# A change to a kernel

A Trainium2 kernel in raw Bass. Each change is traced through the code before it is run; then its result is given, and at the end why.

## The inputs

From the reference program:

~~~python
kernel_name = 'mk_prb_d1_jaxref_r8_0dc7c0'
_drawn_inputs = setup_inputs
def setup_inputs(seed: int=0):
    np.random.seed(seed)
    _w = jnp.asarray
    def _L0_attn_setup():
        import jax, jax.numpy as jnp
        import numpy as np
        HEADS = 16
        DIM_HEAD = 64
        RMS_EPS = 1e-12
        key = jax.random.key(seed)
        k1, k2, k3 = jax.random.split(key, 3)
        b, n, dim = (2, 256, 128)
        dim_inner = HEADS * DIM_HEAD
        x = jax.random.normal(k1, (b, n, dim), dtype=jnp.float32)
        gamma = jnp.ones((dim,), dtype=jnp.float32)
        w_qkv = jax.random.normal(k2, (dim, 3 * dim_inner), dtype=jnp.float32) * dim ** (-0.5)
        w_out = jax.random.normal(k3, (dim_inner, dim), dtype=jnp.float32) * dim_inner ** (-0.5)
        return {'x': x, 'gamma': gamma, 'w_qkv': w_qkv, 'w_out': w_out}
    _L0_attn_in = _L0_attn_setup()
    def _L0_ffn_setup():
        import jax, jax.numpy as jnp
        import numpy as np
        B, S, D, F, E = (2, 256, 128, 512, 8)
        LN_EPS = 1e-05
        def _layer_norm(x, gamma, beta):
            mu = jnp.mean(x, axis=-1, keepdims=True)
            var = jnp.mean(jnp.square(x - mu), axis=-1, keepdims=True)
            return (x - mu) * jax.lax.rsqrt(var + LN_EPS) * gamma + beta
        key = jax.random.key(seed)
        ks = jax.random.split(key, 8)
        def xavier(k, shape):
            fan_in, fan_out = (shape[-1], shape[-2])
            a = jnp.sqrt(6.0 / (fan_in + fan_out))
            return jax.random.uniform(k, shape, jnp.float32, -a, a)
        return {'tgt': jax.random.normal(ks[0], (B, S, D), jnp.float32), 'Wr': xavier(ks[1], (E, D)), 'br': jnp.zeros((E,), jnp.float32), 'W1': xavier(ks[2], (E, F, D)), 'b1': jnp.zeros((E, F), jnp.float32), 'W2': xavier(ks[3], (E, D, F)), 'b2': jnp.zeros((E, D), jnp.float32), 'gamma': jnp.ones((D,), jnp.float32), 'beta': jnp.zeros((D,), jnp.float32)}
    _L0_ffn_in = _L0_ffn_setup()
    _d = {'L0_attn_x': _L0_attn_in['x'], 'L0_attn_gamma': _L0_attn_in['gamma'], 'L0_attn_w_qkv': _L0_attn_in['w_qkv'], 'L0_attn_w_out': _L0_attn_in['w_out'], 'L0_ffn_Wr': _L0_ffn_in['Wr'], 'L0_ffn_br': _L0_ffn_in['br'], 'L0_ffn_W1': _L0_ffn_in['W1'], 'L0_ffn_b1': _L0_ffn_in['b1'], 'L0_ffn_W2': _L0_ffn_in['W2'], 'L0_ffn_b2': _L0_ffn_in['b2'], 'L0_ffn_gamma': _L0_ffn_in['gamma'], 'L0_ffn_beta': _L0_ffn_in['beta']}
    _x0 = _d['L0_attn_x']
    _d['L0_attn_x'] = jax.random.normal(jax.random.fold_in(jax.random.key(seed), 1), (4, 1024, 128), dtype=_x0.dtype)
    del _x0
    return _d
def setup_inputs(seed=0):
    import zlib
    import numpy as np
    out = dict(_drawn_inputs(seed))
    spreads = {'L0_attn_gamma': (1.0, 0.2),
     'L0_ffn_br': (0.0, 0.1),
     'L0_ffn_b1': (0.0, 0.1),
     'L0_ffn_b2': (0.0, 0.1),
     'L0_ffn_gamma': (1.0, 0.2),
     'L0_ffn_beta': (0.0, 0.1)}
    factors = {}
    for name, (base, spread) in spreads.items():
        noise = np.random.default_rng([zlib.crc32(name.encode()), seed]).standard_normal(out[name].shape)
        drawn = base * np.exp(spread * noise) if base else spread * noise
        out[name] = jnp.asarray(drawn.astype(out[name].dtype))
    for name, factor in factors.items():
        out[name] = (out[name] * factor).astype(out[name].dtype)
    return out
~~~

## The kernel

This version passes the check below. Parts that the changes do not touch are left out, as marked.

~~~python
from contextlib import ExitStack
import concourse.bass as bass
from concourse import mybir
ALU = mybir.AluOpType
ACT = mybir.ActivationFunctionType
AX_X = mybir.AxisListType.X
AX_XY = mybir.AxisListType.XY
F32 = mybir.dt.float32
F32R = mybir.dt.float32r
BF16 = mybir.dt.bfloat16
I32 = mybir.dt.int32
U32 = mybir.dt.uint32
P = 128
BANK = 512
# ... lines 15 to 19 left out
def attention_and_experts(nc, x, attn_gamma, w_qkv, w_out, w_router, b_router,
                          w1, b1, w2, b2, ffn_gamma, ffn_beta, out):
    BATCH, SEQ, D = x.shape
    EXPERTS, FF, _ = w1.shape
    HEAD = 64
    HEADS = w_out.shape[0] // HEAD
    PAIRS = HEADS // 2
    TILES = SEQ // P
    ALL_TILES = BATCH * TILES
    GROUP = BANK // P
    FT = FF // P
    SCALE = float(HEAD) ** -0.5
# ... lines 32 to 34 left out
    with ExitStack() as whole:
        def sb(ctx, name, shape, dt=F32):
            return ctx.enter_context(nc.sbuf_tensor(name, shape, dt))
        def ps(ctx, name, shape, dt=F32):
            return ctx.enter_context(nc.psum_tensor(name, shape, dt))
        def sem(name):
            return whole.enter_context(nc.semaphore(name))
        acc = sb(whole, "acc", [P, ALL_TILES, D])
        nT = sb(whole, "nT", [P, ALL_TILES * P])
        nT_hi = sb(whole, "nT_hi", [P, ALL_TILES * P], F32R)
        nT_lo = sb(whole, "nT_lo", [P, ALL_TILES * P], F32R)
        ident = sb(whole, "ident", [P, P])
# ... lines 47 to 50 left out
        wqk_hi = sb(whole, "wqk_hi", [P, 2, P], F32R)
        wqk_lo = sb(whole, "wqk_lo", [P, 2, P], F32R)
# ... lines 53 to 55 left out
        weights = sb(whole, "weights", [P, 2, ALL_TILES])
        CUT = [0, 12, ALL_TILES]
        REGIONS = len(CUT) - 1
        RT = [CUT[r + 1] - CUT[r] for r in range(REGIONS)]
        MOST = max(RT)
        REGION = [2 * n + EXPERTS - 1 for n in RT]
        FIRST_TILE = [sum(REGION[:r]) for r in range(REGIONS + 1)]
        SORTED = FIRST_TILE[REGIONS]
        ZERO_TILES = 6
        ZERO_CUT = [0, -(-REGION[0] // ZERO_TILES), SORTED // ZERO_TILES]
        assert SORTED % ZERO_TILES == 0
        sorted_x = nc.dram_tensor("sorted_x", [SORTED * P, D], F32).ap()
        sorted_y = nc.dram_tensor("sorted_y", [SORTED * P, D], F32).ap()
        x_loaded = [sem(f"x_loaded{i}") for i in range(BATCH)]
        w1_loaded = [sem(f"w1_loaded{i}") for i in range(2)]
        w2_loaded = sem("w2_loaded")
# ... lines 72 to 77 stand in the diff
        scale_ready = sem("scale_ready")
        nrm_ready = sem("nrm_ready")
        turned = sem("turned")
        act_read = sem("act_read")
        bank_free = [sem(f"bank_free{i}") for i in range(4)]
# ... lines 83 to 85 left out
        chosen_ready = sem("chosen_ready")
        counted = sem("counted")
        slots_ready = sem("slots_ready")
        scattered = [sem(f"scattered{i}") for i in range(REGIONS)]
        rows_loaded = [sem(f"rows_loaded{i}") for i in range(2)]
        rows_turned = sem("rows_turned")
        rows_hi = sem("rows_hi")
        rows_split = sem("rows_split")
# ... lines 94 to 103 left out
        def rsqrt_step(dve, n, v, y, t):
            if n == 0:
                return dve.tensor_scalar(t.bitcast(I32), v.bitcast(I32), 1, None, ALU.logical_shift_right)
            if n == 1:
                return dve.tensor_scalar(y.bitcast(I32), t.bitcast(I32), -1.0, float(0x5F3759DF), ALU.mult, ALU.add)
            if (n - 2) % 3 == 0:
                return dve.tensor_tensor(t, y, y, ALU.mult)
            if (n - 2) % 3 == 1:
                return dve.scalar_tensor_tensor(out=t, in0=t, scalar=-0.5, in1=v, op0=ALU.mult, op1=ALU.mult)
            return dve.scalar_tensor_tensor(out=y, in0=t, scalar=1.5, in1=y, op0=ALU.add, op1=ALU.mult)
# ... lines 114 to 117 left out
        def w_hi(act, hp):
            act.wait_ge(qkv_loaded, hp * 16 + 16)
            act.activation(wqk_hi[:], w_raw[:, 0:2], ACT.Copy).then_inc(wqk_hi_done, 1)
        def w_lo(dve, hp):
            dve.wait_ge(wqk_hi_done, hp + 1)
            dve.tensor_tensor(wqk_lo[:], w_raw[:, 0:2], wqk_hi[:].bitcast(F32),
                              ALU.subtract).then_inc(wqk_split, 1)
        with ExitStack() as ph1:
# ... lines 126 to 129 left out
            xn = sb(ph1, "xn", [P, ALL_TILES, D])
            nrm = sb(ph1, "nrm", [P, 2, TILES, D])
# ... lines 132 to 143 left out
            agamma = sb(ph1, "agamma", [P, 1])
            ones = sb(ph1, "ones", [P, P])
            earlier = sb(ph1, "earlier", [P, P])
            before = sb(ph1, "before", [P, EXPERTS, EXPERTS])
# ... lines 148 to 151 left out
            stats = sb(ph1, "stats", [P, MOST, 6])
            moments = sb(ph1, "moments", [P, MOST, 2])
            var2 = sb(ph1, "var2", [P, 2, MOST])
            root = sb(ph1, "root", [P, 2, MOST])
            tmp = sb(ph1, "tmp", [P, 2, MOST])
            nscale = sb(ph1, "nscale", [P, ALL_TILES])
            xnT = sb(ph1, "xnT", [P, 2, BANK])
            first_wins = sb(ph1, "first_wins", [P, EXPERTS])
            logit = [sb(ph1, f"logit{n}", [P, MOST, EXPERTS]) for n in range(2)]
            best = sb(ph1, "best", [P, 2, MOST])
            tied = sb(ph1, "tied", [P, MOST, EXPERTS])
            winner = sb(ph1, "winner", [P, MOST])
            chosen = sb(ph1, "chosen", [P, MOST, EXPERTS])
            pick = [sb(ph1, f"pick{r}", [P, 2, RT[r], EXPERTS]) for r in range(REGIONS)]
            prod = [sb(ph1, f"prod{r}", [P, 2, RT[r], EXPERTS]) for r in range(REGIONS)]
            two_f = [sb(ph1, f"two_f{r}", [P, 2, RT[r]]) for r in range(REGIONS)]
            gap = [sb(ph1, f"gap{r}", [P, RT[r]]) for r in range(REGIONS)]
            second = [sb(ph1, f"second{r}", [P, RT[r]]) for r in range(REGIONS)]
            upto = [sb(ph1, f"upto{r}", [P, EXPERTS, RT[r]]) for r in range(REGIONS)]
            totals = [sb(ph1, f"totals{r}", [P, EXPERTS, RT[r]]) for r in range(REGIONS)]
# ... lines 172 to 176 left out
            slot = sb(ph1, "slot", [P, MOST, EXPERTS])
            past = sb(ph1, "past", [P, max(REGION), EXPERTS])
            expert_f = sb(ph1, "expert_f", [P, max(REGION)])
            tile_expert = sb(ph1, "tile_expert", [P, SORTED], I32)
            rowsT_hi = sb(ph1, "rowsT_hi", [P, 2, P], F32R)
            rowsT_lo = sb(ph1, "rowsT_lo", [P, 2, P], F32R)
            rows = w2_raw[:, 0:2].rearrange("p a b -> p (a b)")[:, 0:2 * LOAD * D].rearrange(
                "p (i q d) -> p i q d", i=2, q=LOAD)
            hidden = w1_raw[:, 0:2 * FT].rearrange("p (i f) d -> p i (f d)", i=2)
            hiddenT = w1_raw[:, 2 * FT:4 * FT].rearrange("p (i f) d -> p i f d", i=2)
# ... lines 187 to 211 stand in the diff
            def has(j, i, tile):
                return i is not None or 0 <= j + tile < SORTED
            def expert_of(eng, tile):
                return eng.value_load(tile_expert[0:1, bass.ds(tile, 1)], min_val=0, max_val=EXPERTS - 1)
            def times(k, i, ring):
                return k // ring
            with nc.Block() as block:
                @block.sync
                def _(sp):
                    for b in range(BATCH):
                        sp.dma_start(acc[:, b * TILES:(b + 1) * TILES],
                                     x_tiles[:, b * TILES:(b + 1) * TILES]).then_inc(x_loaded[b], 16)
                    qkv_weights(sp, 0)
                    sp.wait_ge(set_up, 1)
# ... lines 226 to 231 left out
                    sp.wait_ge(turned, at_unit[("w2", 1)] + 1)
                    for m, (a, b, r) in enumerate(LOADS):
                        if a == FIRST_TILE[r]:
                            sp.wait_ge(scattered[r], 16 * 2 * RT[r])
# ... lines 236 to 239 left out
                def _(pool):
                    pool.memset(zeros[:], 0.0).then_inc(set_up, 1)
                    pool.memset(ident[:], 1.0)
# ... lines 243 to 248 left out
                    pool.memset(before[:], 1.0).then_inc(set_up, 1)
                    pool.wait_ge(set_up, 2)
# ... lines 251 to 253 left out
                    pool.affine_select(out=ident[:], in_=ident[:], pattern=[[1, P]], compare_op=ALU.is_equal,
                                       fill=0.0, base=0, channel_multiplier=-1).then_inc(set_up, 1)
                    pool.affine_select(out=earlier[:], in_=earlier[:], pattern=[[1, P]], compare_op=ALU.is_gt,
                                       fill=0.0, base=0, channel_multiplier=-1).then_inc(set_up, 1)
                    pool.affine_select(out=before[:], in_=before[:], pattern=[[1, EXPERTS], [-1, EXPERTS]],
                                       compare_op=ALU.is_gt, fill=0.0, base=0,
                                       channel_multiplier=0).then_inc(set_up, 1)
                    pool.tensor_copy(tile_no[:], tile_no_int[:]).then_inc(set_up, 1)
                    for r in range(REGIONS):
                        for i in range(r + 1):
                            pool.wait_ge(zeroed[i], 16 * (ZERO_CUT[i + 1] - ZERO_CUT[i]))
                        pool.wait_ge(slots_ready, r + 1)
                        for t in range(CUT[r], CUT[r + 1]):
                            for n in range(2):
                                pool.indirect_dma_start(
# ... lines 269 to 277 stand in the diff
                    w1_src = w1.rearrange("e (f p) d -> p (e f) d", p=P)
                    with nc.allow_non_contiguous_dma(reason="one column of gamma"):
                        act.dma_start(agamma[:], attn_gamma.rearrange("(p a) -> p a", a=1)).then_inc(small_loaded, 16)
                    act.dma_start(wr_raw[:], w_router).then_inc(small_loaded, 16)
# ... lines 282 to 285 left out
                        act.dma_start(w1_raw[:, i * half:(i + 1) * half],
                                      w1_src[:, i * half:(i + 1) * half]).then_inc(w1_loaded[i], 16)
                    act.dma_start(w2_raw[:], w2.rearrange("e d f -> d e f")).then_inc(w2_loaded, 16)
                    act.dma_start(b2_all[:], b2.partition_broadcast(P)).then_inc(b2_loaded, 16)
# ... lines 290 to 297 stand in the diff
                        ins.then_inc(nrm_ready, 1)
                    def evacuate(u):
                        kind, n = units[u]
                        src = bank[u % 4]
                        act.wait_ge(turned, u + 1)
                        cols = slice(n * BANK, (n + 1) * BANK)
                        if kind == "w1":
                            act.activation(w1T_hi[:, n], src[:], ACT.Copy).then_inc(act_read, 1)
                        elif kind == "n":
                            act.activation(nT[:, cols], src[:], ACT.Copy, scale=agamma[:, 0:1])
                            act.activation(nT_hi[:, cols], src[:], ACT.Copy,
                                           scale=agamma[:, 0:1]).then_inc(bank_free[u % 4], 1)
                        elif kind == "wr":
                            act.activation(wrT[:], src[:, 0:EXPERTS], ACT.Copy).then_inc(bank_free[u % 4], 1)
                        elif kind == "xn":
                            if n >= 2:
                                act.wait_ge(logits_done, n - 1)
                            act.activation(xnT[:, n % 2], src[:], ACT.Copy).then_inc(bank_free[u % 4], 1)
                        elif kind == "w2":
                            act.activation(w2T[:, n].rearrange("p f d -> p (f d)"), src[:],
                                           ACT.Copy).then_inc(bank_free[u % 4], 1)
                        elif kind == "b1":
                            act.activation(b1T[:], src[:, 0:EXPERTS * FT], ACT.Copy).then_inc(bank_free[u % 4], 1)
# ... lines 321 to 324 left out
                    for u in range(len(units)):
                        if units[u] == ("w1", 0):
                            normed(0)
                        if units[u] == ("w2", 0):
# ... lines 329 to 341 stand in the diff
                        if has(j, i, 1):
                            rows_to_hi(j + 1, k + 1)
                        if has(j, i, -1):
# ... lines 345 to 348 left out
                                                     bias=b1T[:, bass.ds(e * FT + f, 1)])
                            ins.then_inc(relu_done, 1)
                        if has(j, i, -3):
# ... lines 352 to 361 stand in the diff
                @block.vector
                def _(dve):
                    steps = [0]
                    def then(ins):
                        steps[0] += 1
                        ins.then_inc(dve_step, 1)
                        dve.wait_ge(dve_step, steps[0])
                    dve.sem_inc(rows_turned, LOAD + 1)
                    dve.sem_inc(expert_copied, 4)
                    for n in range(RESULTS):
                        dve.sem_inc(expert_stored[n], 16)
                    def statistics(r):
                        for t in range(RT[r]):
                            if t == 0 or (CUT[r] + t) % TILES == 0:
                                dve.wait_ge(x_loaded[(CUT[r] + t) // TILES], 16)
                            ins = dve.bn_stats(stats[:, t], acc[:, CUT[r] + t])
                        then(ins)
                        for t in range(RT[r]):
                            ins = dve.bn_aggr(moments[:, t], stats[:, t])
                        then(ins)
                    def layernorm(r):
                        n = RT[r]
                        tiles = slice(CUT[r], CUT[r + 1])
                        var, y, t = var2[:, :, 0:n], root[:, :, 0:n], tmp[:, :, 0:n]
                        dve.tensor_scalar(mean[:, tiles], moments[:, 0:n, 0], 1.0, None, ALU.mult)
                        dve.tensor_scalar(var[:, 0], moments[:, 0:n, 1], LN_EPS, None, ALU.add)
                        then(dve.tensor_scalar(var[:, 1], moments[:, 0:n, 1], float(D), TINY, ALU.mult, ALU.max))
                        for step in range(RSQRT_STEPS):
                            then(rsqrt_step(dve, step, var, y, t))
                        then(dve.tensor_scalar(rstd[:, tiles], y[:, 0], 1.0, None, ALU.mult))
                        for g in range(CUT[r] // GROUP, CUT[r + 1] // GROUP):
                            for i in range(g * GROUP, (g + 1) * GROUP):
                                ins = dve.tensor_scalar(xn[:, i], acc[:, i], mean[:, i:i + 1], rstd[:, i:i + 1],
                                                        ALU.subtract, ALU.mult)
                            ins.then_inc(xn_ready, 1)
                        then(dve.tensor_tensor(t[:, 0], y[:, 1], var[:, 1], ALU.mult))
                        then(dve.tensor_tensor(t[:, 0], t[:, 0], y[:, 0], ALU.mult))
                        then(dve.tensor_scalar(t[:, 0], t[:, 0], RMS_EPS, None, ALU.max))
                        then(dve.reciprocal(t[:, 1], t[:, 0]))
                        dve.tensor_scalar(nscale[:, tiles], t[:, 1], float(D) ** 0.5, None,
                                          ALU.mult).then_inc(scale_ready, 1)
                    def lower(e):
                        u = at_unit[("w1", e)]
                        dve.wait_ge(act_read, w1_units.index(u) + 1)
                        dve.tensor_tensor(w1T_lo[:, e], bank[u % 4][:], w1T_hi[:, e].bitcast(F32),
                                          ALU.subtract).then_inc(bank_free[u % 4], 1)
                    def router(r):
# ... lines 409 to 412 left out
                        dve.wait_ge(logits_done, CUT[r + 1] // GROUP)
                        then(dve.tensor_tensor(bias, lbank[:, 0:n], br_all[:].unsqueeze(1).broadcast_to(over),
                                               ALU.add))
                        for place, values in ((0, bias), (1, rest)):
                            top, mine = best[:, place, 0:n], pick[r][:, place]
                            then(dve.tensor_reduce(top, values, AX_X, ALU.max))
                            then(dve.tensor_tensor(ties, values, top.unsqueeze(2).broadcast_to(over), ALU.is_equal))
                            then(dve.tensor_tensor(ties, ties, first_wins[:].unsqueeze(1).broadcast_to(over),
                                                   ALU.mult))
                            then(dve.tensor_reduce(won, ties, AX_X, ALU.max))
                            then(dve.tensor_tensor(mine, ties, won.unsqueeze(2).broadcast_to(over), ALU.is_equal))
                            if place == 0:
                                then(dve.scalar_tensor_tensor(out=rest, in0=mine, scalar=LOWEST, in1=bias,
                                                              op0=ALU.mult, op1=ALU.add))
                        dve.tensor_tensor(chosen[:, 0:n], pick[r][:, 0], pick[r][:, 1],
                                          ALU.add).then_inc(chosen_ready, 1)
                        dve.tensor_tensor(gap[r][:], best[:, 1, 0:n], best[:, 0, 0:n],
                                          ALU.subtract).then_inc(exp_asked, 1)
                    def places(r):
                        n = RT[r]
                        toks = slice(CUT[r], CUT[r + 1])
                        put, at = upto[r], slot[:, 0:n]
                        dve.wait_ge(counted, r + 1)
                        dve.tensor_copy(totals[r][:], tbank_counts(1, r).rearrange("p t e -> p e t"))
                        then(dve.tensor_copy(at, tbank_counts(0, r)))
                        then(dve.tensor_tensor_scan(put[:].rearrange("p e t -> p (e t)"),
                                                    restart[r][:].rearrange("p e t -> p (e t)"),
                                                    totals[r][:].rearrange("p e t -> p (e t)"),
                                                    0.0, ALU.mult, ALU.add))
                        then(dve.tensor_scalar(tiles_int[:], put[:, :, n - 1], 1.0 / P,
                                               (P - 1) / P - 0.5 + 0.5 / P, ALU.mult, ALU.add))
                        then(dve.tensor_copy(tiles_of[:], tiles_int[:]))
                        then(dve.tensor_tensor(small[:], before[:], tiles_of[:].unsqueeze(1).broadcast_to(
                            [P, EXPERTS, EXPERTS]), ALU.mult))
                        then(dve.tensor_reduce(base[:], small[:], AX_X, ALU.add))
                        then(dve.tensor_tensor(ends[r][:], base[:], tiles_of[:], ALU.add))
                        then(dve.tensor_scalar(base[:], base[:], float(P), float(FIRST_TILE[r] * P), ALU.mult, ALU.add))
                        then(dve.tensor_tensor(put[:], put[:], totals[r][:], ALU.subtract))
                        then(dve.tensor_tensor(put[:], put[:], base[:].unsqueeze(2).broadcast_to(
                            [P, EXPERTS, n]), ALU.add))
                        then(dve.tensor_tensor(at, at, put[:].rearrange("p e t -> p t e"), ALU.add))
                        then(dve.tensor_tensor(prod[r][:], pick[r][:], at.unsqueeze(1).broadcast_to(
# ... lines 455 to 470 stand in the diff
                        then(dve.tensor_tensor(weights[:, 1, toks], second[r][:], weights[:, 0, toks], ALU.mult))
                    statistics(0)
                    layernorm(0)
                    statistics(1)
                    dve.wait_ge(small_loaded, 16 * 4)
                    dve.wait_ge(set_up, 6)
                    router(0)
                    places(0)
# ... lines 479 to 499 stand in the diff
                        if has(j, i, 1):
                            rows_to_lo(j + 1, k + 1)
                        if has(j, i, 0):
                            dve.wait_ge(hidden_done, j + 1)
                            dve.tensor_copy(hidden[:, k % 2], bank[k % 2][:]).then_inc(hidden_copied, 1)
                        if has(j, i, -2):
                            dve.wait_ge(expert_stored[(k - 2) % RESULTS], times(k - 2, i, RESULTS) * 16 + 16)
                            dve.wait_ge(expert_out, j - 1)
# ... lines 508 to 513 stand in the diff
                    def turn(u):
                        kind, n = units[u]
                        if u >= 4:
                            pe.wait_ge(bank_free[u % 4], freed(u - 4))
                        dst = bank[u % 4]
                        if kind == "w1":
                            if n % (EXPERTS // 2) == 0:
                                pe.wait_ge(w1_loaded[n // (EXPERTS // 2)], 16)
                            for f in range(FT):
                                ins = pe.transpose(dst[:, f * P:(f + 1) * P], w1_raw[:, n * FT + f], ident[:])
                        elif kind == "w2":
                            if n == 0:
                                pe.wait_ge(w2_loaded, 16)
                            for f in range(FT):
                                ins = pe.transpose(dst[:, f * P:(f + 1) * P], w2_raw[:, n, f * P:(f + 1) * P],
                                                   ident[:])
                        elif kind == "wr":
                            ins = pe.transpose(dst[:, 0:EXPERTS], wr_raw[:], ident[0:EXPERTS, 0:EXPERTS])
                        elif kind == "b1":
                            ins = pe.transpose(dst[:, 0:EXPERTS * FT], b1_raw[:],
                                               ident[0:EXPERTS * FT, 0:EXPERTS * FT])
                        else:
                            b = n // per_batch
                            if kind == "xn":
# ... lines 538 to 540 left out
                            for q in range(GROUP):
                                t = n * GROUP + q
                                src = xn[:, t] if kind == "xn" else nrm[:, b % 2, t % TILES]
                                ins = pe.transpose(dst[:, q * P:(q + 1) * P], src, ident[:])
                        ins.then_inc(turned, 1)
                    def logits(g):
                        u = at_unit[("xn", g)]
# ... lines 548 to 554 stand in the diff
                        ins.then_inc(logits_done, 1)
                    def count(r):
                        pe.wait_ge(chosen_ready, r + 1)
                        pe.matmul(tbank_counts(0, r), earlier[:], chosen[:, 0:RT[r]], start=True, stop=True)
                        pe.matmul(tbank_counts(1, r), ones[:], chosen[:, 0:RT[r]], start=True, stop=True).then_inc(counted, 1)
                    pe.wait_ge(small_loaded, 16 * 4)
                    pe.wait_ge(set_up, 5)
# ... lines 562 to 568 stand in the diff
                        if kind == "xn" and n not in (0, GROUPS0):
                            logits(n - 1)
                        if kind == "xn" and n in (GROUPS0 - 1, ALL_GROUPS - 1):
                            logits(n)
# ... lines 573 to 578 stand in the diff
                        m, n = load_of[j]
                        if n == 0:
                            pe.wait_ge(rows_loaded[m % 2], m // 2 * 16 + 16)
# ... lines 582 to 587 stand in the diff
                            e_out = tile_experts[j - 2]
# ... lines 589 to 594 stand in the diff
                            for f in range(FT):
                                ins = pe.transpose(bank[2 + (k - 1) % 2][:, f * P:(f + 1) * P],
                                                   hidden[:, (k - 1) % 2, f * P:(f + 1) * P], ident[:])
                            ins.then_inc(hidden_turned, 1)
                        if has(j, i, 0):
                            pe.wait_ge(rows_split, j + 1)
                            w_hi = w1T_hi[:, bass.ds(e_in, 1)].rearrange("p e f -> p (e f)")
                            w_lo = w1T_lo[:, bass.ds(e_in, 1)].rearrange("p e f -> p (e f)")
                            pe.matmul(bank[k % 2][:], rowsT_hi[:, k % 2], w_hi, start=True, stop=False)
                            pe.matmul(bank[k % 2][:], rowsT_hi[:, k % 2], w_lo, start=False, stop=False)
                            pe.matmul(bank[k % 2][:], rowsT_lo[:, k % 2], w_hi, start=False,
                                      stop=True).then_inc(hidden_done, 1)
                        if has(j, i, -2):
                            pe.wait_ge(relu_done, j - 1)
                            pe.wait_ge(expert_copied, j - 3 + 4)
                            for f in range(FT):
                                ins = pe.matmul(obank[k % 2][:], hiddenT[:, (k - 2) % 2, f],
# ... lines 612 to 617 stand in the diff
        attn_consts = sem("attn_consts")
        max_scores = sem("max_scores")
        max_taken = sem("max_taken")
        misc_ready = sem("misc_ready")
# ... lines 622 to 645 left out
        with ExitStack() as ph2:
# ... lines 647 to 650 left out
            v_hi = [sb(ph2, f"v_hi{i}", [P, TILES, 2, HEAD + 1], F32R) for i in range(2)]
            v_lo = [sb(ph2, f"v_lo{i}", [P, TILES, 2, HEAD], F32R) for i in range(2)]
            RING = 6
            PROBS = 4
            probs = sb(ph2, "probs", [P, PROBS, BANK])
# ... lines 656 to 662 left out
            scale = sb(ph2, "scale", [HEAD, 2, BANK])
# ... lines 664 to 671 left out
            places = sb(ph2, "places", [P, 2 * GROUP], U32)
# ... lines 673 to 778 left out
            with nc.Block() as block:
                @block.sync
                def _(sp):
# ... lines 782 to 833 left out
                    for p in range(BATCH):
                        sp.wait_ge(y_added, n_y((PAIRS - 1) * BATCH + p, 1) + 3)
                        sp.dma_start(out_tiles[:, p * TILES:(p + 1) * TILES],
                                     acc[:, p * TILES:(p + 1) * TILES]).then_inc(stored, 16)
                    sp.wait_ge(stored, 16 * BATCH)
                @block.gpsimd
                def _(pool):
# ... lines 841 to 850 left out
                    pool.tensor_copy(ident16[:], ident[:]).then_inc(attn_consts, 1)
# ... lines 852 to 854 left out
                    for kind, g, c, _ in order:
                        if kind == "gather" and g:
# ... lines 857 to 860 left out
                            pool.sem_inc(waited, 1)
                            pool.indirect_dma_start(
                                two_y[:, n], None, sorted_y,
                                bass.IndirectOffsetOnAxis(ap=places[:, n:n + 1], axis=0)).then_inc(gathered, 16)
# ... lines 865 to 872 left out
                def _(act):
                    act.sem_inc(probs_ready, 2)
                    def project(p, n, u):
# ... lines 876 to 878 left out
                        if n < 4:
                            dst, cols = (q_a, k_a)[n // 2][i], slice(n % 2 * BANK, (n % 2 + 1) * BANK)
                            for s in range(2):
                                act.activation(dst[s][0:HEAD, cols], src[s * HEAD:(s + 1) * HEAD, :],
                                               ACT.Copy).then_inc(hi_done, 1)
                        else:
                            t = (n - 4) * GROUP
                            act.activation(v_hi[i][:, t:t + GROUP, :, 0:HEAD],
                                           src[:].rearrange("p (t s c) -> p t s c", s=2, c=HEAD),
                                           ACT.Copy).then_inc(v_hi_done, 1)
                    def shifts(g, half, u):
                        act.wait_ge(misc_ready, u + 1)
                        act.activation(shift[:, half], misc_ps[u % 2][0:GROUP, 0:P], ACT.Copy,
                                       scale=-1.0).then_inc(shift_turned, 1)
                    for kind, g, c, u in order:
                        if kind == "score":
# ... lines 895 to 899 left out
                            for p, ring in ((probs, PROBS), (p_hi, RING)):
                                ins = act.activation(p[:, n_chunk(g, c) % ring, 0:width],
                                                     score_ps[n_chunk(g, c) % 2][:, 0:width], ACT.Exp,
                                                     scale=SCALE)
# ... lines 904 to 910 left out
                        elif kind == "pv_low" and c in LAST:
# ... lines 912 to 916 left out
                            act.activation(raw[:, g % 2, half], head_ps[0:HEAD + 1, cols],
                                           ACT.Copy).then_inc(raw_out, 1)
                @block.vector
                def _(dve):
                    def project(p, n, u):
# ... lines 922 to 932 left out
                        for s in range(2):
# ... lines 934 to 936 left out
                            ins = dve.tensor_tensor(lo, src[s * HEAD:(s + 1) * HEAD, :], hi, ALU.subtract)
# ... lines 938 to 947 left out
                    def combine(hp, part):
# ... lines 949 to 957 left out
                        elif step in ("first", "second"):
# ... lines 959 to 961 left out
                            ins = dve.scalar_tensor_tensor(out=one, in0=two_y[:, n * GROUP + q],
# ... lines 963 to 976 left out
                        elif step == "gamma":
                            ins = dve.tensor_tensor(x_row[:], x_row[:], fgamma[:].unsqueeze(1).broadcast_to(
                                [P, GROUP, D]), ALU.mult)
                        elif step == "beta":
                            ins = dve.tensor_tensor(x_row[:], x_row[:], fbeta[:].unsqueeze(1).broadcast_to(
                                [P, GROUP, D]), ALU.add)
                        else:
                            toks = slice(hp * GROUP, (hp + 1) * GROUP)
                            ins = dve.tensor_tensor(acc[:, toks], acc[:, toks], x_row[:], ALU.add)
# ... lines 986 to 990 left out
                    def normalise(g, half):
# ... lines 992 to 994 left out
                        dve.tensor_tensor(heads[s * HEAD:(s + 1) * HEAD, cols], raw[0:HEAD, s, half], scale[:, half],
                                          ALU.mult).then_inc(normalised, 1)
                    def add_y(p, n, u):
                        tile0 = p % BATCH * TILES + n * GROUP
                        toks = slice(tile0, tile0 + GROUP)
# ... lines 1000 to 1002 left out
                        dve.tensor_tensor(acc[:, toks], misc_ps[u % 2][:].rearrange("p (t d) -> p t d", t=GROUP),
                                          acc[:, toks], ALU.add).then_inc(y_added, 1)
                    dve.sem_inc(pv_done, RING)
                    dve.sem_inc(y_added, 2)
# ... lines 1007 to 1025 left out
                def _(pe):
# ... lines 1027 to 1039 left out
                    def project(p, n, u):
                        toks = (p % BATCH) * SEQ
# ... lines 1042 to 1078 left out
                    def shifts(g, half, u):
                        dst = misc_bank(u)
                        pe.wait_ge(max_taken, n_max(g, HALF_MAX[half]) + 1)
                        pe.transpose(dst[0:GROUP, 0:P], row_max[:, g % 2, half * GROUP:(half + 1) * GROUP],
                                     ident[:]).then_inc(misc_ready, 1)
# ... lines 1084 to 1148 left out
def kernel(**inputs):
# ... lines 1150 to 1155 left out
    for name in _INS:
        a = _np.ascontiguousarray(inputs[name])
        arrays[f"in_{name}_dram"] = a
        args.append(nc.dram_tensor(f"in_{name}_dram", a.shape, _mybir.dt.from_np(a.dtype), kind="ExternalInput").ap())
    for i, (shape, dtype) in enumerate(_OUTS):
        dt = _mybir.dt.from_np(_np.dtype(dtype))
        args.append(nc.dram_tensor(f"out_{i}_dram", shape, dt, kind="ExternalOutput").ap())
# ... lines 1163 to 1166 left out
~~~

## The check

Each version is built for the chip and then run in the instruction-level simulator with its race detector on. The run must end, and the outputs must be finite and agree with the reference within bounds. A version can fail by a data race, a semaphore race, a deadlock, NaN or inf, wrong values, a read of memory that it has not written, or a refusal by the build. The simulator fills memory that was never written with NaN and refuses most reads of bytes that still belong to an earlier tile.

## Change 1, to the kernel above

~~~diff
--- before.py
+++ after.py
@@ -72,6 +72,10 @@
         small_loaded = sem("small_loaded")
         b2_loaded = sem("b2_loaded")
         set_up = sem("set_up")
+        experts_known = sem("experts_known")
+        spare_turned = sem("spare_turned")
+        spare_copied = sem("spare_copied")
+        nrm_scaled = sem("nrm_scaled")
         zeroed = [sem(f"zeroed{i}") for i in range(REGIONS)]
         dve_step = sem("dve_step")
         xn_ready = sem("xn_ready")
@@ -187,25 +191,40 @@
             result = sb(ph1, "result", [P, RESULTS, D])
             bank = [ps(ph1, f"bank{i}", [P, BANK]) for i in range(4)]
             obank = [ps(ph1, f"obank{i}", [P, D]) for i in range(2)]
-            lbank = ps(ph1, "lbank", [P, MOST, EXPERTS])
             tbank = ps(ph1, "tbank", [P, BANK])
-            turned_rows = [tbank[:, 0:P], lbank[:].rearrange("p t e -> p (t e)")[:, 0:P]]
-            assert 2 * MOST * EXPERTS <= BANK
+            spare = ps(ph1, "spare", [P, BANK])
+            lbank = tbank[:, 0:MOST * EXPERTS].rearrange("p (t e) -> p t e", e=EXPERTS)
+            turned_rows = [tbank[:, 0:P], tbank[:, P:2 * P]]
+            assert 3 * MOST * EXPERTS <= BANK
             per_batch = TILES // GROUP
             GROUPS0 = RT[0] // GROUP
+            EARLY = 4
             ALL_GROUPS = ALL_TILES // GROUP
             units = ([("wr", 0), ("b1", 0)] + [("xn", g) for g in range(GROUPS0)]
                      + [("w1", e) for e in range(4)] + [("w2", e) for e in range(4)]
                      + [("xn", g) for g in range(GROUPS0, ALL_GROUPS)] + [("w2", e) for e in range(4, EXPERTS)]
-                     + [("n", g) for g in range(4)] + [("w1", e) for e in range(4, EXPERTS)]
-                     + [("n", g) for g in range(4, ALL_GROUPS)])
+                     + [("w1", e) for e in range(4, EXPERTS)] + [("n", g) for g in range(EARLY)])
             at_unit = {unit: u for u, unit in enumerate(units)}
             w1_units = [u for u, (kind, _) in enumerate(units) if kind == "w1"]
             def tbank_counts(n, r):
                 w = MOST * EXPERTS
-                return tbank[:, n * w:n * w + RT[r] * EXPERTS].rearrange("p (t e) -> p t e", e=EXPERTS)
+                return tbank[:, (n + 1) * w:(n + 1) * w + RT[r] * EXPERTS].rearrange("p (t e) -> p t e", e=EXPERTS)
             def freed(u):
                 return u // 4 + 1
+            BESIDE = {}
+            def at_step(j, kind, *n):
+                BESIDE.setdefault(j, []).append((kind, *n))
+            for g in range(EARLY, ALL_GROUPS):
+                j = 1 + 3 * (g - EARLY)
+                at_step(j, "scale", g, 0)
+                at_step(j + 1, "scale", g, 1)
+                at_step(j + 2, "turn", g)
+                at_step(j + 3, "copy", g)
+                at_step(j + 4, "copy_hi", g)
+            at_step(14, "experts", 1)
+            at_step(15, "weights", 1)
+            at_step(15, "wqk_hi", 0)
+            at_step(16, "wqk_lo", 0)
             def expert_steps(eng, step):
                 for j in range(SORTED + 3):
                     step(j, j, None)
@@ -269,9 +288,12 @@
                                     sorted_x, bass.IndirectOffsetOnAxis(ap=slots[:, n, t:t + 1], axis=0),
                                     xn[:, t], None).then_inc(scattered[r], 16)
                     for g in range(ALL_GROUPS):
-                        u = at_unit[("n", g)]
                         cols = slice(g * BANK, (g + 1) * BANK)
-                        pool.wait_ge(bank_free[u % 4], freed(u))
+                        if g < EARLY:
+                            u = at_unit[("n", g)]
+                            pool.wait_ge(bank_free[u % 4], freed(u))
+                        else:
+                            pool.wait_ge(spare_copied, g - EARLY + 1)
                         pool.tensor_tensor(nT_lo[:, cols], nT[:, cols], nT_hi[:, cols].bitcast(F32), ALU.subtract)
                 @block.scalar
                 def _(act):
@@ -290,8 +312,6 @@
                     def normed(b):
                         act.wait_ge(xn_ready, (b + 1) * per_batch)
                         act.wait_ge(scale_ready, 1 if (b + 1) * TILES <= CUT[1] else 2)
-                        if b >= 2:
-                            act.wait_ge(turned, at_unit[("n", (b - 1) * per_batch - 1)] + 1)
                         for t in range(TILES):
                             ins = act.activation(nrm[:, b % 2, t], xn[:, b * TILES + t], ACT.Copy,
                                                  scale=nscale[:, b * TILES + t:b * TILES + t + 1])
@@ -329,13 +349,13 @@
                             exponentials(0)
                         if units[u] == ("w2", 4):
                             normed(1)
-                        if units[u] == ("w1", 4):
-                            normed(2)
-                            normed(3)
+                        if units[u] == ("n", 0):
                             exponentials(1)
                         evacuate(u)
                     def step(j, k, i):
                         if has(j, i, -1):
+                            if j - 1 == FIRST_TILE[1]:
+                                act.wait_ge(experts_known, 1)
                             e = expert_of(act, j - 1)
                         if k == 0 and i is None:
                             rows_to_hi(0, 0)
@@ -352,10 +372,19 @@
                             act.wait_ge(expert_copied, j - 2 + 4)
                             act.dma_start(sorted_y[bass.ds((j - 3) * P, P), :],
                                           result[:, k % RESULTS]).then_inc(expert_stored[k % RESULTS], 16)
+                        for kind, *n in BESIDE.get(j, ()):
+                            if kind == "copy":
+                                act.wait_ge(spare_turned, n[0] - EARLY + 1)
+                                act.activation(nT[:, n[0] * BANK:(n[0] + 1) * BANK], spare[:], ACT.Copy,
+                                               scale=agamma[:, 0:1])
+                            elif kind == "copy_hi":
+                                act.activation(nT_hi[:, n[0] * BANK:(n[0] + 1) * BANK], spare[:], ACT.Copy,
+                                               scale=agamma[:, 0:1]).then_inc(spare_copied, 1)
+                            elif kind == "wqk_hi":
+                                w_hi(act, 0)
                     def rows_to_hi(j, k):
                         act.wait_ge(rows_turned, j + 1 + (LOAD + 1))
                         act.activation(rowsT_hi[:, k % 2], turned_rows[k % 2], ACT.Copy).then_inc(rows_hi, 1)
-                    w_hi(act, 0)
                     act.wait_ge(set_up, 7)
                     act.sem_inc(waited, 1)
                     expert_steps(act, step)
@@ -455,16 +484,17 @@
                             [P, 2, n, EXPERTS]), ALU.mult))
                         then(dve.tensor_reduce(two_f[r][:], prod[r][:], AX_X, ALU.add))
                         dve.tensor_copy(slots[:, :, toks], two_f[r][:]).then_inc(slots_ready, 1)
-                    def experts_and_weights(r):
-                        toks = slice(CUT[r], CUT[r + 1])
+                    def experts_of(r):
                         n = REGION[r]
                         over = [P, n, EXPERTS]
                         dve.wait_ge(set_up, 6)
                         then(dve.tensor_tensor(past[:, 0:n], tile_no[:, 0:n].unsqueeze(2).broadcast_to(over),
                                                ends[r][:].unsqueeze(1).broadcast_to(over), ALU.is_ge))
                         then(dve.tensor_reduce(expert_f[:, 0:n], past[:, 0:n], AX_X, ALU.add))
-                        then(dve.tensor_scalar(tile_expert[:, FIRST_TILE[r]:FIRST_TILE[r + 1]], expert_f[:, 0:n],
-                                               float(EXPERTS - 1), None, ALU.min))
+                        dve.tensor_scalar(tile_expert[:, FIRST_TILE[r]:FIRST_TILE[r + 1]], expert_f[:, 0:n],
+                                          float(EXPERTS - 1), None, ALU.min).then_inc((set_up, experts_known)[r], 1)
+                    def weights_of(r):
+                        toks = slice(CUT[r], CUT[r + 1])
                         dve.wait_ge(exp_done, r + 1)
                         then(dve.tensor_scalar(gap[r][:], second[r][:], 1.0, None, ALU.add))
                         then(dve.reciprocal(weights[:, 0, toks], gap[r][:]))
@@ -479,21 +509,22 @@
                     for e in range(4):
                         lower(e)
                     layernorm(1)
-                    experts_and_weights(0)
+                    experts_of(0)
+                    weights_of(0)
                     router(1)
-                    places(1)
-                    experts_and_weights(1)
-                    dve.sem_inc(set_up, 1)
                     for e in range(4, EXPERTS):
                         lower(e)
+                    places(1)
+                    dve.wait_ge(set_up, 7)
                     dve.wait_ge(b2_loaded, 16)
-                    w_lo(dve, 0)
                     def rows_to_lo(j, k):
                         dve.wait_ge(rows_hi, j + 1)
                         dve.tensor_tensor(rowsT_lo[:, k % 2], turned_rows[k % 2], rowsT_hi[:, k % 2].bitcast(F32),
                                           ALU.subtract).then_inc(rows_split, 1)
                     def step(j, k, i):
                         if has(j, i, -2):
+                            if j - 2 == FIRST_TILE[1]:
+                                dve.wait_ge(experts_known, 1)
                             e = expert_of(dve, j - 2)
                         if k == 0 and i is None:
                             rows_to_lo(0, 0)
@@ -508,6 +539,20 @@
                             dve.tensor_tensor(result[:, (k - 2) % RESULTS], obank[k % 2][:],
                                               b2_all[:, bass.ds(e, 1)].rearrange("p e d -> p (e d)"),
                                               ALU.add).then_inc(expert_copied, 1)
+                        for kind, *n in BESIDE.get(j, ()):
+                            if kind == "scale":
+                                g, half = n
+                                for q in (2 * half, 2 * half + 1):
+                                    t = g * GROUP + q
+                                    ins = dve.tensor_scalar(nrm[:, g // 2 % 2, t % TILES], xn[:, t],
+                                                            nscale[:, t:t + 1], None, ALU.mult)
+                                ins.then_inc(nrm_scaled, 1)
+                            elif kind == "experts":
+                                experts_of(1)
+                            elif kind == "weights":
+                                weights_of(1)
+                            elif kind == "wqk_lo":
+                                w_lo(dve, 0)
                     expert_steps(dve, step)
                 @block.tensor
                 def _(pe):
@@ -548,7 +593,7 @@
                         r = 1 if g >= GROUPS0 else 0
                         pe.wait_ge(bank_free[u % 4], freed(u))
                         if g == GROUPS0:
-                            pe.wait_ge(chosen_ready, 1)
+                            pe.wait_ge(slots_ready, 1)
                         for q in range(GROUP):
                             ins = pe.matmul(lbank[:, g * GROUP + q - CUT[r]], xnT[:, g % 2, q * P:(q + 1) * P], wrT[:],
                                             start=True, stop=True)
@@ -562,7 +607,7 @@
                     for u, (kind, n) in enumerate(units):
                         if (kind, n) == ("w1", 0):
                             count(0)
-                        if (kind, n) == ("n", 0):
+                        if (kind, n) == ("n", 1):
                             pe.wait_ge(slots_ready, 1)
                             count(1)
                         turn(u)
@@ -573,6 +618,7 @@
                     for u in range(len(units) - 4, len(units)):
                         pe.wait_ge(bank_free[u % 4], freed(u))
                     pe.wait_ge(set_up, 7)
+                    pe.wait_ge(slots_ready, 2)
                     pe.sem_inc(waited, 1)
                     tile_experts = {}
                     def turn_rows(j, k, i):
@@ -582,6 +628,8 @@
                         pe.transpose(turned_rows[k % 2], rows[:, m % 2, n], ident[:]).then_inc(rows_turned, 1)
                     def step(j, k, i):
                         if has(j, i, 0):
+                            if j == FIRST_TILE[1]:
+                                pe.wait_ge(experts_known, 1)
                             tile_experts[k] = expert_of(pe, j)
                             e_in = tile_experts[k]
                         if has(j, i, -2):
@@ -589,6 +637,7 @@
                         if k == 0 and i is None:
                             turn_rows(0, 0, None)
                         if has(j, i, 1):
+                            pe.wait_ge(rows_split, j + 1)
                             turn_rows(j + 1, k + 1, i)
                         if has(j, i, -1):
                             pe.wait_ge(hidden_copied, j)
@@ -612,6 +661,16 @@
                                                 w2T[:, bass.ds(e_out, 1), f].rearrange("p e d -> p (e d)"),
                                                 start=(f == 0), stop=(f == FT - 1))
                             ins.then_inc(expert_out, 1)
+                        for kind, *n in BESIDE.get(j, ()):
+                            if kind == "turn":
+                                g = n[0]
+                                pe.wait_ge(nrm_scaled, 2 * (g - EARLY) + 2)
+                                if g > EARLY:
+                                    pe.wait_ge(spare_copied, g - EARLY)
+                                for q in range(GROUP):
+                                    ins = pe.transpose(spare[:, q * P:(q + 1) * P],
+                                                       nrm[:, g // 2 % 2, (g * GROUP + q) % TILES], ident[:])
+                                ins.then_inc(spare_turned, 1)
                     expert_steps(pe, step)
         wout_loaded = sem("wout_loaded")
         mask_zeroed = sem("mask_zeroed")
~~~

### Trace

1. Hunks in order.
- Four new semaphores: `experts_known`, `spare_turned`, `spare_copied`, `nrm_scaled`.
- `lbank` becomes a view of `tbank`; new PSUM tensor `spare`; both `turned_rows` lie in `tbank`; units reordered, only four "n" units; counts shifted by `w`; `BESIDE` table.
- Pool: `nT_lo` for g ≥ 4 waits on `spare_copied`.
- ACT `normed`: the `b >= 2` wait goes.
- ACT: `normed(2)`, `normed(3)` go; `exponentials(1)` moves to ("n", 0); wait on `experts_known`.
- ACT step: "copy", "copy_hi" read `spare`; `w_hi` moves into the loop.
- DVE: `experts_of` and `weights_of` split; the `tile_expert` write increments `set_up` or `experts_known`.
- DVE order: `lower(4..7)` before `places(1)`; `w_lo` moves; wait on `experts_known`.
- DVE step: "scale" writes `nrm`; "experts", "weights", "wqk_lo".
- PE `logits`: `chosen_ready` becomes `slots_ready`.
- PE: `count(1)` at ("n", 1); `slots_ready` 2; `experts_known`; `rows_split` j+1; "turn" into `spare`.

2. Numbers. TILES 8, GROUP 4, RT [12, 20], MOST 20, REGION [31, 47], FIRST_TILE [0, 31, 78], GROUPS0 3, w = 160. Units: wr 0, b1 1, xn0-2 at 2-4, w1 0-3 at 5-8, w2 0-3 at 9-12, xn3-7 at 13-17, w2 4-7 at 18-21, w1 4-7 at 22-25, n0-3 at 26-29. `BESIDE`: g=4 scale at 1, 2, turn 3, copy 4, copy_hi 5; g=5 at 4-8; g=6 at 7-11; g=7 at 10-14; experts 14, weights and wqk_hi 15, wqk_lo 16. PSUM: four `bank`, two `obank`, `tbank`, `spare` are eight tensors, none above 2 KiB per partition. In `tbank`, `lbank` is columns 0-159, counts 160-319 and 320-479, `turned_rows` 0-127 and 128-255; 480 ≤ 512.

3. Do `lbank` and the counts collide in `tbank`? The Trainium skill, "PSUM — Partial Sum Buffer", states that two engines in one bank and quadrant collide even at disjoint columns. `router(0)` reads after `logits_done` 3. `count(0)` waits `chosen_ready` 1, at the end of the `then` chain. `places(0)` reads after `counted` 1. `logits(3)` now waits `slots_ready` 1, the last instruction of `places(0)`. `router(1)` waits `logits_done` 8, `count(1)` waits `chosen_ready` 2, `places(1)` waits `counted` 2, and the first `turn_rows` follows `pe.wait_ge(slots_ready, 2)`. Each handover has its wait. Every matmul there is `start=True, stop=True`, so cleared bits lose no sum.

4. Does `turned_rows` collide in the loop? The transpose of row j+1 waits `rows_split` j+1, the DVE read of row j, which waited `rows_hi` j+1, the ACT read. ACT reads row j+1 after `rows_turned` j+2+(LOAD+1); DVE after `rows_hi` j+2. At j=0: ACT, DVE, then PE on row 1. At j=76, row 77 waits `rows_split` 77. The bank is used by one engine at a time.

5. Does the new unit order deadlock? PE turns w1 4-7 (22-25); DVE runs `router(1)` (needs `logits(7)` at unit 17), then `lower(4..7)`. n0 at 26 needs `lower(4)`. `count(1)` precedes unit 27 and needs only `router(1)`. `places(1)` follows `count(1)`. `exponentials(1)` before `evacuate(26)` follows `router(1)`; its body is left out. No cycle in the printed lines.

6. `set_up`: six increments from Pool in the printed lines, the seventh now from the `tile_expert` write of `experts_of(0)`, after `dve.wait_ge(set_up, 6)`. The waits for 5 and 6 cannot be met by it, and 7 needs it. PE, ACT and DVE wait for 7 before `expert_of`. Tile 31 is loaded by PE at j=31, ACT at j=32, DVE at j=33, each behind `experts_known` 1, given at DVE step 14. `past` and `expert_f` are reused long after the wait for 7. This closes.

7. `nrm` rewritten by "scale". g=4 writes `nrm[:, 0, 0:4]`, last read by unit 26. DVE step 0 waits `hidden_done` 1, a matmul issued after all unit transposes; the Trainium skill, "TensorE: Matmul & The Clock Gate", states that matmuls complete in program order. g=5, 6, 7 write `nrm[:,0,4:8]`, `nrm[:,1,0:4]`, `nrm[:,1,4:8]`, each once. `nscale` and `xn` of region 1 came from `layernorm(1)`, many `then` waits earlier. "turn" g waits `nrm_scaled` 2(g-4)+2: 2, 4, 6, 8, one increment per half. The sorted rows are ordered separately through `scattered`.

8. `spare`. PE turn g=4 at step 3; ACT "copy" at step 4 waits `spare_turned` 1; "copy_hi" at step 5 increments `spare_copied`. PE turn g=5 at its step 6 waits `spare_copied` 1. Can ACT step 5 wait on PE step 6? It needs `rows_turned` for row 6 (PE step 5), `expert_copied` j+2 = 7 (third DVE result, step 4). No cycle. g=7: turn at 12 waits 3, given at ACT step 11. "copy" has no increment of its own, but "copy_hi" follows on ACT's FIFO queue, the same pairing as in `evacuate`, and in step 5 the `relu_done` activations lie between. Pool reads `nT` and `nT_hi` for g after `spare_copied` g-3. `nT` columns 2048-4095 are all written by step 14.

9. `w_hi` at ACT step 15 waits `qkv_loaded` 16; `w_lo` at DVE step 16 waits `wqk_hi_done` 1. ACT step 15 needs PE step 14 and DVE step 14 at most. `weights_of(1)` at step 15 waits `exp_done` 2, given before the loop; it writes `gap[1]` after ACT read it. Outside `weights_of`, `weights` is read only in phase two.

10. Aliases: `rows` lies in `w2_raw`; SP waits `turned` at ("w2", 1)+1 = 11, unchanged. `hidden` lies in `w1_raw`, read by units up to 25; DVE writes it after `hidden_done`, ACT's `hiddenT` after later PE work. Closed by matmul order.

11. Left out: the PE wait for "n" units (lines 538-540), the rows-ring wait in SP (236-239), `exponentials`. With two `normed` calls, units n0-3 need `nrm_ready` 1 and 2 only. `rows_turned` still counts one per row. Operands: the DVE pointer scalar `nscale[:, t:t+1]` is fp32 SBUF; ACT reads PSUM; Pool touches SBUF only.

12. Scatter: Pool region 1 waits `slots_ready` 2, now after `lower(7)`; rows of region 1 load behind `scattered[1]`. Pool's later waits on `spare_copied` come after the scatters are issued, so they block nothing in the loop.

13. Weighing. No fault is found in the printed lines. The riskiest new access is the transpose into `turned_rows[k % 2]` in the same bank as the half ACT and DVE read; `pe.wait_ge(rows_split, j + 1)` closes it. Next is `count`/`logits` sharing `tbank`, closed by the `slots_ready` waits, and the unsignalled "copy" read of `spare`. The forecast is a pass, with a race as the remaining risk.

Verdict before the run: it passes the check (chance of passing: 72 in 100).

### Result

The version passed the check. It also gave the right result on a Trainium2 chip.

## Why change 1 passed

A near version failed with a data race:

~~~text
PsumBankConflict: PSUM bank conflict (core 0): Activation READ(tbank) and the earlier PE WRITE(tbank) both use PSUM bank 6, partitions 0-31, and nothing orders them: the earlier instruction is PE instruction #152 and engine Activation is only synchronized with PE instructions through #151.
Prior Instruction I-6060 :  PE Matmult out=[dt.float32@tbank_set+128:[[512, 128], [1, 128]]] in=[dt.float32@ident_set:[[128, 128], [1, 128]], dt.float32@w2_raw_set+128:[[4096, 128], [1, 128]]] start_tensor_calc=True stop_tensor_calc=True is_transpose=True tile_size=(128, 128) tile_position=(0, 0)  update:S[rows_turned]++1
[cut]
~~~

From that version to this one:

~~~diff
--- before.py
+++ after.py
@@ -594,5 +594,5 @@
                         pe.wait_ge(bank_free[u % 4], freed(u))
                         if g == GROUPS0:
-                            pe.wait_ge(chosen_ready, 1)
+                            pe.wait_ge(slots_ready, 1)
                         for q in range(GROUP):
                             ins = pe.matmul(lbank[:, g * GROUP + q - CUT[r]], xnT[:, g % 2, q * P:(q + 1) * P], wrT[:],
@@ -638,4 +638,5 @@
                             turn_rows(0, 0, None)
                         if has(j, i, 1):
+                            pe.wait_ge(rows_split, j + 1)
                             turn_rows(j + 1, k + 1, i)
                         if has(j, i, -1):
~~~

The change puts both halves of `turned_rows` into `tbank` (columns 0-127 and 128-255); before, the second half lay in `lbank`, a separate PSUM tensor. The Trainium skill, "PSUM — Partial Sum Buffer", gives the deciding rule: two engines in one bank and quadrant collide even at disjoint columns.

The line that keeps it right is `pe.wait_ge(rows_split, j + 1)` before `turn_rows(j + 1, k + 1, i)`. `rows_split` reaches j+1 when DVE's `rows_to_lo` has read row j, and that read waited on `rows_hi` j+1, ACT's read of the same row. PE transposes row j+1 only after both readers have left the bank. The other line that differs, `slots_ready` for `chosen_ready` in `logits`, orders `logits(3)` after DVE's reads of the counts in `places(0)`; the message shown does not concern it.

Without it, PE's wait on `rows_split` comes later in the step, before the matmuls, so the transpose of row 1 directly follows that of row 0. The message shows this: I-6060 writes `tbank_set+128`, which is `turned_rows[1]`, updates `rows_turned`, and is PE #152, while ACT is synchronized only through #151. The line of the ACT instruction is cut from the message. `rows_to_hi` is the only ACT read of `tbank` in the printed code, and `rows_to_hi(0, 0)` on columns 0-127 waits only for the transpose of row 0, the PE instruction before I-6060. By the skill's rule this collision could also harm a chip run (not run). The passing version gave the right result on a chip.

The trace in hindsight. The forecast was right. Step 4 decided it: it traced ACT read, DVE read, then PE transpose through `rows_hi` and `rows_split`, and step 13 named `pe.wait_ge(rows_split, j + 1)` as the closing line. Step 9 is false in one number: ACT step 15 needs PE step 15, not 14, because `rows_to_hi(16, 16)` waits for row 16, which PE transposes in its step 15. That transpose waits on `rows_split` 16, given in DVE step 14, so no cycle follows. Step 5 rested on the left-out body of `exponentials`, step 11 on the left-out ring wait in SP and PE's wait for the "n" units, step 6 on no `set_up` increment in left-out Pool lines. The pass settles these for the checker, along with the "copy" read of `spare` that has no increment of its own; the chip run gave right values.

To carry over. When a change moves two halves of a PSUM double buffer into one bank, check that each PE write to one half waits on the last ScalarE and VectorE read of the other half; alternating columns order nothing.
